# A change to a kernel

A Trainium2 kernel in raw Bass. Each change is traced through the code before it is run; then its result is given, and at the end why.

## The inputs

From the reference program:

~~~python
kernel_name = 'mk_decoder_postln_d2_seqx_r4_bc47c2'
~~~

The reference program's inputs, by name, type and shape:

~~~text
x: float32 [8, 100, 256]
ctx_1024: float32 [8, 361, 256]
mask_Bx1xSxS2_ik1: int32 [8, 1, 100, 361]
L0_attn_Wa_w: float32 [64, 256]
L0_attn_Wa_b: float32 [64]
L0_attn_B_w: float32 [64, 256]
L0_attn_C_w: float32 [256, 64]
L0_attn_D_w: float32 [256, 256]
L0_xattn_Wq: float32 [256, 256]
L0_xattn_bq: float32 [256]
L0_xattn_Wk: float32 [256, 256]
L0_xattn_bk: float32 [256]
L0_xattn_Wv: float32 [256, 256]
L0_xattn_bv: float32 [256]
L0_xattn_Wo: float32 [256, 256]
L0_xattn_bo: float32 [256]
L0_ffn_gate_w: float32 [8, 256]
L0_ffn_expert_w: float32 [8, 256, 256]
L0_ffn_expert_b: float32 [8, 256]
L0_ffn_combine_w: float32 [256, 256]
L1_attn_norm_w: float32 [4, 256]
L1_attn_W_in: float32 [4, 1024, 256]
L1_attn_conv_w: float32 [4, 512, 4]
L1_attn_conv_b: float32 [4, 512]
L1_attn_W_x: float32 [4, 96, 512]
L1_attn_W_dt: float32 [4, 512, 64]
L1_attn_b_dt: float32 [4, 512]
L1_attn_A_log: float32 [4, 512, 16]
L1_attn_D: float32 [4, 512]
L1_attn_W_out: float32 [4, 256, 512]
L1_xattn_Wq: float32 [256, 256]
L1_xattn_bq: float32 [256]
L1_xattn_Wk: float32 [256, 256]
L1_xattn_bk: float32 [256]
L1_xattn_Wv: float32 [256, 256]
L1_xattn_bv: float32 [256]
L1_xattn_Wo: float32 [256, 256]
L1_xattn_bo: float32 [256]
L1_ffn_clip_x: float32 [1]
L1_ffn_clip_down: float32 [1]
L1_ffn_w_gate: float32 [704, 256]
L1_ffn_w_up: float32 [704, 256]
L1_ffn_w_down: float32 [256, 704]
~~~

## The kernel

This version passes the check below. Parts that the changes do not touch are left out, as marked.

~~~python
from contextlib import ExitStack
import concourse.bass as bass
from concourse import mybir
ALU = mybir.AluOpType
ACT = mybir.ActivationFunctionType
F32 = mybir.dt.float32
BF16 = mybir.dt.bfloat16
I32 = mybir.dt.int32
AX = mybir.AxisListType
RMAX = bass.bass_isa.ReduceOp.max
B, S, D = 8, 100, 256
SK = 361
T = B * S
P = 128
KD = D // P
NST = 64
# ... lines 17 to 23 left out
RK, NS, DC = 64, 16, 4
G = 2
GB = B // G
GT = GB * S
I = 704
IC = 8
IP = I // IC
QMAX = 127.0
# ... lines 32 to 34 left out
ROUND = 12582912.0
# ... lines 36 to 111 left out
def wait(eng, sem, value):
    if isinstance(value, int) and value <= 0:
        return
    eng.wait_ge(sem, value)
class Steps:
    def __init__(self, eng, sem):
        self.eng, self.sem, self.n = eng, sem, 0
    def mark(self, ins):
        ins.then_inc(self.sem, 1)
        self.n += 1
# ... lines 122 to 126 left out
    def take(self, *shape, dtype=F32):
        n = 1
        for s in shape:
            n *= s
        words = n if dtype != BF16 else (n + 1) // 2
        a = self.t[:, self.at:self.at + words]
        self.at += words
        if dtype != F32:
            a = a.bitcast(dtype)
        if len(shape) == 2:
            a = a.rearrange("p (a b) -> p a b", a=shape[0])
        elif len(shape) == 3:
            a = a.rearrange("p (a b c) -> p a b c", a=shape[0], b=shape[1])
        elif len(shape) == 4:
            a = a.rearrange("p (a b c d) -> p a b c d", a=shape[0], b=shape[1], c=shape[2])
        return a
def decoder(nc, inp, out):
    ctx = ExitStack()
    with ctx:
        def sem(name):
            return ctx.enter_context(nc.semaphore(name))
        def sb(name, shape, dt=F32):
            return ctx.enter_context(nc.sbuf_tensor(name, shape, dt))
        ps = ctx.enter_context(nc.psum_tensor("ps", [P, 8, 512], F32))
        psf = ps[:, :, :].rearrange("p k n -> p (k n)")
        x_tok = sb("x_tok", [S, B, D])
        xm = sb("xm", [S, B, D])
        ident = sb("ident", [P, P])
        identb = sb("identb", [P, P], BF16)
        cst = sb("cst", [P, 4])
        ones_row = sb("ones_row", [1, P])
        wq, wk, wv = (sb(n, [P, KD, D]) for n in ("wq", "wk", "wv"))
        wo = sb("wo", [P, 4, D])
# ... lines 160 to 166 stand in the diff
        kT = front.take(2, KD, SK)
        vv = front.take(2, KC * H, 32)
        qm = front.take(2, 2 * KD, S)
# ... lines 170 to 173 left out
        zt = front.take(2, D)
        x2 = front.take(2, D)
        x1 = front.take(2, D)
# ... lines 177 to 183 left out
        xT0 = front.take(KD, T)
        hst = front.take(T)
        dec = front.take(T)
        wa, wb = front.take(KD, NST), front.take(KD, NST)
        cw_, dw_ = front.take(D), front.take(KD, D)
# ... lines 189 to 206 left out
        xc = mam.take(G, CD, GT)
        sz = mam.take(G, CD, GT)
        y2 = mam.take(CD, GT)
        ut = Region(arena, mam.at).take(CD, GT)
        htok = mam.take(GB, D)
# ... lines 212 to 225 left out
        ffn = Region(arena, attn_end)
        wg_f, wu_f = ffn.take(IC, D), ffn.take(IC, D)
        wd_f = ffn.take(KD, I)
        wg_q, wu_q = ffn.take(IC, D, dtype=BF16), ffn.take(IC, D, dtype=BF16)
        wd_q = ffn.take(KD, I, dtype=BF16)
        wgT, wuT = ffn.take(KD, I, dtype=BF16), ffn.take(KD, I, dtype=BF16)
        wdT = ffn.take(IC, D, dtype=BF16)
        xT5 = ffn.take(KD, T)
        xqT = ffn.take(KD, T, dtype=BF16)
        hh = ffn.take(IC, T)
        hq = ffn.take(IC, T, dtype=BF16)
        sil = ffn.take(2, GT)
# ... lines 238 to 245 stand in the diff
        consts = sem("consts")
        dve_steps, act_steps, pool_steps = sem("dve_steps"), sem("act_steps"), sem("pool_steps")
        n_stat, n_step, n_root = sem("n_stat"), sem("n_step"), sem("n_root")
        ab_full, dec_ready, h_ready, y_full, z1_ready, xt_full, xt_ready, xo_ready = (sem(n) for n in (
            "ab_full", "dec_ready", "h_ready", "y_full", "z1_ready", "xt_full", "xt_ready", "xo_ready"))
        z1_out = sem("z1_out")
        hstat = sb("hstat", [P, 2, 5, QUAD])
        anyv = sb("anyv", [P, 4])
        astep, vstep = Steps(nc.scalar, act_steps), Steps(nc.vector, dve_steps)
# ... lines 255 to 260 stand in the diff
        def fin(g, at):
            k, r = divmod(g - at, H)
            return (k - 1,) if r == 0 and 0 <= k - 1 < B else ()
# ... lines 264 to 267 left out
        class Attn:
# ... lines 269 to 326 left out
            def wait_free(self, eng, b, name):
                wait(eng, self.prod_free[self.place[b, name] % 3], self.place[b, name] // 3)
# ... lines 329 to 335 left out
        def load_attn(sp, layer):
            for dst, name in ((wq, "Wq"), (wk, "Wk"), (wv, "Wv"), (wo, "Wo"), (bq, "bq"), (bk, "bk")):
                sp.dma_start(dst[:], inp[f"L{layer}_{name}"]).then_inc(ld_attn, 16)
            sp.dma_start(bvb[:, :], inp[f"L{layer}_bv"].to_broadcast([P, D])).then_inc(ld_attn, 16)
            sp.dma_start(bob[:, :], inp[f"L{layer}_bo"].to_broadcast([S, D])).then_inc(ld_attn, 16)
# ... lines 341 to 351 left out
        def step(ins):
            vstep.mark(ins)
            vstep.settle()
        class Norms:
# ... lines 356 to 385 stand in the diff
        held = sb("held", [1, 1])
        a_bias = sem("a_bias")
        def table(act, which):
            act.add_instruction(mybir.InstLoadActFuncSet(
                name=nc.get_next_instruction_name(), act_func_set_id=which, engine=mybir.EngineType.Activation))
        def mm(outp, lhsT, rhs, first, last):
            return nc.tensor.matmul(outp, lhsT, rhs, start=first, stop=last)
        def pe_k(pe, a, b, par, c):
# ... lines 394 to 399 left out
            for k in range(KD):
                last = mm(o, wk[:, k, c * P:(c + 1) * P], ctxT[:, par, k], k == 0, k == KD - 1)
            last.then_inc(a.prod_full, 1)
        def pe_v(pe, a, b, par, kc):
# ... lines 404 to 406 left out
            for k in range(KD):
                last = mm(o, ctxT[:, par, k, kc * P:kc * P + rows(kc)], wv[:, k, :], k == 0, k == KD - 1)
# ... lines 409 to 421 left out
        def pe_scores(pe, a, n):
# ... lines 423 to 429 left out
            wait(pe, a.exp_ready, n * QUAD)
# ... lines 431 to 448 left out
        def pe_values(pe, a, n):
# ... lines 450 to 452 left out
            if qd == 0:
                wait(pe, a.cT_ready, b)
# ... lines 455 to 460 left out
        def pe_sums(pe, a, b):
            pe.wait_ge(a.cT_ready, b + 1)
            a.wait_free(pe, b, "SM")
            mm(ps[:, a.bank(b, "SM"), 0:4 * S], spread, cT[:, b % 2], True, True).then_inc(a.prod_full, 1)
        def pe_o(pe, a, b, par):
# ... lines 466 to 470 left out
            for qd in range(4):
                last = mm(ps[0:S, a.bank(b, "O"), 0:D], cT[:, par, qd * S:(qd + 1) * S], wo[:, qd, :], qd == 0, qd == 3)
            last.then_inc(a.prod_full, 1)
        def pe_turn(pe, a, b, name, src):
            a.wait_free(pe, b, name)
            for k in range(KD):
                last = nc.tensor.transpose(ps[:, a.bank(b, name), k * S:(k + 1) * S], src[:, k * P:(k + 1) * P],
                                           ident[0:S, 0:S])
            last.then_inc(a.prod_full, 1)
        def pe_logits(pe, a, b, par):
            a.wait_read(pe, b, "XT")
            a.wait_free(pe, b, "LG")
            for k in range(KD):
                last = mm(ps[0:S, a.bank(b, "LG"), 0:E], x2T[:, par, k * S:(k + 1) * S], gatew[:, k], k == 0, k == KD - 1)
            last.then_inc(a.prod_full, 1)
        def pe_experts(pe, a, b, par, j):
# ... lines 487 to 491 left out
            for k in range(KD):
                mm(o, x2T[:, par, k * S:(k + 1) * S], exw[:, k, j * 2 * D:(j + 1) * 2 * D], k == 0, False)
            mm(o, ones3[0:65, :], exb3[0:65, j * 2 * D:(j + 1) * 2 * D], False, True).then_inc(a.prod_full, 1)
        def pe_combine(pe, a, b, par):
            a.wait_read(pe, b, "MT")
            a.wait_free(pe, b, "CM")
# ... lines 498 to 505 stand in the diff
                        pe_scores(pe, a, n)
                    if has_quad(n - 2):
                        pe_values(pe, a, n - 2)
# ... lines 509 to 536 left out
                else:
                    for b in pre(g, AT["1XT"]):
                        pe.wait_ge(a.in_ready, b + 1)
                        pe_turn(pe, a, b, "XT", x1[0:S, b % 2])
# ... lines 541 to 548 left out
                        pe.wait_ge(a.x_ready, b + 1)
                        pe_turn(pe, a, b, "FT", x2[0:S, b % 2])
        def pe_xt(pe, b):
            pe.wait_ge(z1_out, b + 1)
# ... lines 553 to 561 stand in the diff
            n = f"K{c}"
            act.wait_ge(a.prod_full, a.full(b, n))
            if c == 0:
                wait(act, a.s_full, (b - 1) * QUADS)
            nc.scalar.activation(kT[:, par, c], ps[:, a.bank(b, n), 0:SK], ACT.Identity,
                                 bias=bk[:, c:c + 1], scale=1.0).then_inc(a.freed(b, n), 1)
        def act_exp(act, a, v):
            n, i = divmod(v, QUAD)
            act.wait_ge(a.max_ready, 2 * n + i // 2 + 1)
            nc.scalar.activation(es[0:S, v % 8, 0:SK], ps[0:S, i, 0:SK], ACT.Exp,
                                 bias=hstat[0:S, n % 2, 0, i:i + 1], scale=1.0,
                                 accum_out=hstat[0:S, n % 2, 1, i:i + 1]).then_inc(a.exp_ready, 1)
        def act_probs(act, a, n, r):
            b, qd = divmod(n, QUADS)
            name = f"T{qd}{r}"
            act.wait_ge(a.prod_full, a.full(b, name))
            wait(act, a.av_full, n - 1)
            nc.scalar.activation(aT[:, n % 2, r * QUAD * S:(r + 1) * QUAD * S], ps[:, a.bank(b, name), 0:QUAD * S],
                                 ACT.Copy).then_inc(a.freed(b, name), 1)
# ... lines 581 to 588 stand in the diff
                if i and has_quad(n - 1):
                    act_probs(act, a, n - 1, i - 1)
                for c in range(KD):
                    for b in pre(g, AT["Kc"][c]):
                        act_k(act, a, b, b % 2, c)
                for b in fin(g, AT["C"]):
                    act.wait_ge(a.av_full, (b + 1) * QUADS)
                    nc.scalar.activation(cT[:, b % 2], ps[:, 4, 0:4 * S], ACT.Copy).then_inc(a.cT_ready, 1)
                if a.layer == 0:
                    for b in fin(g, AT["XT"]):
                        act_turn(act, a, b, "XT", x2T[:, b % 2])
                    for b in fin(g, AT["LG"]):
                        st = stat[0:S, b % 2]
                        act.wait_ge(a.lg_ready, b + 1)
                        nc.scalar.activation(probs[0:S, b % 2], ps[0:S, a.bank(b, "LG"), 0:E], ACT.Exp,
                                             bias=st[:, 12:13], scale=1.0,
                                             accum_out=st[:, 13:14]).then_inc(a.freed(b, "LG"), 1)
                    for j in range(E // 2):
                        for b in fin(g, AT["E"][j]):
                            act.wait_ge(a.prod_full, a.full(b, f"E{j}"))
                            wait(act, a.so_free, b * 4 + j - 1)
                            nc.scalar.activation(so[0:S, j % 2], ps[0:S, a.bank(b, f"E{j}"), :], ACT.Tanh,
                                                 scale=0.5).then_inc(a.th_ready, 1)
                    for b in fin(g, AT["MT"]):
                        act_turn(act, a, b, "MT", mxT[:, b % 2], 0.5)
                else:
                    for b in pre(g, AT["1XTc"]):
                        act_turn(act, a, b, "XT", x2T[:, b % 2])
                    if g == H * B + 8:
                        act_ffn_weights(act)
                    for b in fin(g, AT["1FTc"]):
                        act.wait_ge(a.prod_full, a.full(b, "FT"))
                        nc.scalar.activation(xT5[:, :, b * S:(b + 1) * S],
                                             ps[:, a.bank(b, "FT"), 0:KD * S].rearrange("p (k t) -> p k t", k=KD),
                                             ACT.Copy).then_inc(a.freed(b, "FT"), 1)
# ... lines 624 to 630 stand in the diff
            for j in range(i, i + k):
                e = es[0:S, (n * QUAD + j) % 8, 0:SK]
                rs = hstat[0:S, n % 2, 2, j:j + 1]
                ready = a.prob_ready[j // 2]
                nc.gpsimd.tensor_scalar(e, e, rs, 1.0, ALU.mult, ALU.mult).then_inc(ready, 1)
        def pool_attn(pool, a):
            for g in STEPS:
                n, i = divmod(g, QUAD)
                if a.layer == 1 and i == 0 and has_quad(n - 1):
                    pool_scale(pool, a, n - 1, 0, 4)
                if a.layer == 0:
                    for at in ("N1", "N2"):
                        for b in fin(g, AT[at]):
                            norm_root(pool, b % 2)
                else:
                    for b in pre(g, AT["1x"]):
                        norm_root(pool, b % 2)
                    for b in pre(g, AT["1xe"]):
                        pool.wait_ge(a.in_ready, b + 1)
                        nc.gpsimd.tensor_tensor(x_tok[:, b, :], x1[0:S, b % 2], bob[:, :], ALU.add).then_inc(xo2, 1)
                    for b in fin(g, AT["1N"]):
                        norm_root(pool, b % 2)
        def pool_bias_parts(pool):
            G_ = nc.gpsimd
            def cast(n, r0, r1):
                G_.tensor_scalar(exb3[r0:r1, :], exb[r0:r1, :], 1.0, 1.0, ALU.mult, ALU.mult).then_inc(a_bias, 1)
                pool.wait_ge(a_bias, n)
            def left(n, r0, r1):
                G_.tensor_tensor(exb[r0:r1, :], exb[r0:r1, :], exb3[r0:r1, :], ALU.subtract).then_inc(a_bias, 1)
                pool.wait_ge(a_bias, n)
            G_.memset(ones3[0:65, :], 0.0).then_inc(a_bias, 1)
            for k, r in enumerate((0, 32, 64)):
                pool.wait_ge(a_bias, k + 1)
                G_.memset(ones3[r:r + 1, :], 1.0).then_inc(a_bias, 1)
# ... lines 665 to 672 left out
        def pool_front(pool):
            for b in range(B):
                norm_root(pool, b % 2)
            pool.wait_ge(ld_attn, 16 * N_ATTN)
            for b in range(B):
                pool.wait_ge(xt_full, b + 1)
                nc.gpsimd.tensor_tensor(x_tok[:, b, :], x_tok[:, b, :], bob[:, :], ALU.add).then_inc(xo_ready, 1)
# ... lines 680 to 684 left out
        def dve_v(dve, a, b, par, kc):
# ... lines 686 to 688 left out
            if kc == 0:
                wait(dve, a.av_full, (b - 1) * QUADS)
            nc.vector.tensor_tensor(vv[0:r, par, kc * H:(kc + 1) * H, 0:DK],
                                    ps[0:r, a.bank(b, n), 0:D].rearrange("p (h d) -> p h d", h=H),
                                    bvb[0:r, :].rearrange("p (h d) -> p h d", h=H), ALU.add).then_inc(a.freed(b, n), 1)
# ... lines 694 to 702 left out
        def dve_scale(dve, a, n, i, k):
            dve.wait_ge(a.exp_ready, n * QUAD + i + k)
            st = hstat[0:S, n % 2]
# ... lines 706 to 737 left out
        def dve_gates(dve, a, b, par):
            st = stat[0:S, par]
# ... lines 740 to 743 left out
            pj = pr.rearrange("p (o j) -> p o j", o=1).to_broadcast([S, E, E])
            pe_ = pr.rearrange("p (e o) -> p e o", o=1).to_broadcast([S, E, E])
            vstep.mark(nc.vector.tensor_tensor(cmp1[0:S], pj, pe_, ALU.is_gt))
            step(nc.vector.tensor_tensor(cmp2[0:S], pj, pe_, ALU.is_equal))
            step(nc.vector.tensor_tensor(cmp2[0:S], cmp2[0:S], ltri[0:S], ALU.mult))
            step(nc.vector.tensor_tensor(cmp1[0:S], cmp1[0:S], cmp2[0:S], ALU.add))
            step(nc.vector.tensor_reduce(st[:, 16:24], cmp1[0:S], AX.X, ALU.add))
            step(nc.vector.scalar_tensor_tensor(pr, st[:, 16:24], float(TOP), pr, ALU.is_lt, ALU.mult))
        def dve_mix(dve, a, b, par, j):
            m, pr = mx[0:S, par], probs[0:S, par]
            dve.wait_ge(a.th_ready, b * 4 + j + 1)
            nc.vector.scalar_tensor_tensor(so[0:S, j % 2], so[0:S, j % 2], 1.0, ps[0:S, a.bank(b, f"E{j}"), :],
                                           ALU.add, ALU.mult).then_inc(a.freed(b, f"E{j}"), 1)
            a.wait_read(dve, b, f"E{j}")
            for e in (2 * j, 2 * j + 1):
                src = so[0:S, j % 2, (e % 2) * D:(e % 2 + 1) * D]
                if e == 0:
                    step(nc.vector.tensor_scalar(m, src, pr[:, 0:1], None, ALU.mult))
                    continue
                ins = nc.vector.scalar_tensor_tensor(m, src, pr[:, e:e + 1], m, ALU.mult, ALU.add)
                if e % 2:
                    ins.then_inc(a.so_free, 1)
                    dve.wait_ge(a.so_free, b * 4 + j + 1)
                else:
                    step(ins)
        def dve_resid(dve, a, b):
            z = zt[0:S, b % 2]
            dve.wait_ge(a.prod_full, a.full(b, "O"))
            if a.layer == 1:
                dve.wait_ge(xo2, b + 1)
            nc.vector.tensor_tensor(z, ps[0:S, a.bank(b, "O"), 0:D], x_tok[:, b, :],
# ... lines 775 to 783 stand in the diff
                        dve_mask(dve, a, b, b % 2)
                for kc in range(KC):
                    for b in pre(g, AT["Vc"][kc]):
                        dve_v(dve, a, b, b % 2, kc)
                if a.layer == 0:
# ... lines 789 to 794 left out
                    for b in fin(g, AT["N1e"]):
                        norm_end(dve, b % 2, zt[0:S, b % 2], x2[0:S, b % 2], a.x_ready)
                    for b in fin(g, AT["LG"]):
                        dve.wait_ge(a.prod_full, a.full(b, "LG"))
                        V.tensor_reduce(stat[0:S, b % 2, 12:13], ps[0:S, a.bank(b, "LG"), 0:E], AX.X, ALU.max,
                                        negate=True).then_inc(a.lg_ready, 1)
                    for b in fin(g, AT["G"]):
# ... lines 802 to 805 left out
                    for b in fin(g, AT["N2"]):
                        z = zt[0:S, b % 2]
                        dve.wait_ge(a.prod_full, a.full(b, "CM"))
                        V.tensor_tensor(z, ps[0:S, a.bank(b, "CM"), 0:D], x2[0:S, b % 2],
                                        ALU.add).then_inc(a.freed(b, "CM"), 1)
                        a.wait_read(dve, b, "CM")
                        norm_start(b % 2, z)
                    for b in fin(g, AT["N2e"]):
                        norm_end(dve, b % 2, zt[0:S, b % 2], x_tok[:, b, :], a.y_ready)
                        dve.wait_ge(a.y_ready, b + 1)
                        V.tensor_copy(xm[:, b, :], x_tok[:, b, :]).then_inc(a.out_ready, 1)
                else:
# ... lines 818 to 834 left out
                    if g == H * (B - 1) + 10:
                        step(V.memset(onesf[:, :], 1.0))
                        vstep.mark(V.tensor_scalar(dgs[:, 0], ident[:, :], sd[:, 0:1], None, ALU.mult))
                        V.tensor_scalar(dgs[:, 1], ident[:, :], sd[:, 1:2], None, ALU.mult).then_inc(f_diag, 1)
                    for b in fin(g, AT["1A"]):
# ... lines 840 to 842 left out
                        V.tensor_copy(x_tok[:, b, :], x2[0:S, b % 2]).then_inc(a.out_ready, 1)
# ... lines 844 to 869 left out
        def p_free(eng, m, n):
            wait(eng, m_free[place[m, n] % 2], place[m, n] // 2)
# ... lines 872 to 905 left out
        def sp_rows_in(sp, m, g, nq):
# ... lines 907 to 910 left out
            for which, dst in ((0, bbc), (1, cbc)):
                src = bc_dram[g, which, nq * SEGMENT:(nq + 1) * SEGMENT, :].rearrange("(o r) t -> o (r t)", o=1)
                sp.dma_start(dst[:, nq], src.to_broadcast([P, SEGMENT * GT])).then_inc(m_bcin[nq], 16)
# ... lines 914 to 942 left out
        def pm_in(pe, m, e):
            if e == 0:
                pe.wait_ge(ld_w, 80 * (m // G + 1))
# ... lines 946 to 958 left out
        def pm_dt(pe, m, c):
# ... lines 960 to 963 left out
            mm(ps[:, p_bank(m, n), 0:GT], w_dt[0:RK, c * P:(c + 1) * P], dbc[0:RK, :], True, True).then_inc(m_full, 1)
        def pm_reduce(pe, unit):
            m, u = divmod(unit, UNITS)
            c, nq = divmod(u, NQ)
            if nq == 0:
                wait(pe, m_y2, CD * m + c - 1)
# ... lines 970 to 973 left out
            if nq == NQ - 1:
                pe.wait_ge(m_skip, m // G + 1)
                last = mm(ps[:, 4 + c % 2, 0:GT], dgd[:, c], xc[:, m % G, c], False, True)
            last.then_inc(m_red, 1)
        def pm_out(pe, m):
            pe.wait_ge(ld_wo, 16 * (m // G + 1))
# ... lines 980 to 1017 left out
        def am_square(act, m, g):
# ... lines 1019 to 1022 left out
            wait(act, m_delta, CD * m)
# ... lines 1024 to 1029 left out
            nc.scalar.activation(msq[0:S, 8:12], msq[0:S, 4:8], ACT.Exp, scale=-0.5).then_inc(m_rs, 1)
# ... lines 1031 to 1035 left out
        def am_turned(act, m):
            act.wait_ge(ld_w, 80 * (m // G + 1))
            for k in range(KD):
                n = f"T{k}"
                p_full(act, m, n)
                nc.scalar.activation(hT[:, k], ps[:, p_bank(m, n), 0:GT], ACT.Identity,
                                     scale=nw[:, k:k + 1]).then_inc(p_done(m, n), 1)
        def am_conv(act, m, g, c):
            n = f"X{c}"
            p_full(act, m, n)
            nc.scalar.activation(xc[:, g, c], ps[:, p_bank(m, n), 0:GT], ACT.Identity, bias=cvb[:, c:c + 1],
                                 scale=cvw[:, DC * c + DC - 1:DC * c + DC]).then_inc(m_acc, 1)
# ... lines 1048 to 1058 left out
        def am_dbc(act, m):
            p_full(act, m, "DB")
            wait(act, m_bcout, 16 * m)
            nc.scalar.activation(dbc[0:RK + 2 * NS, :], ps[0:RK + 2 * NS, p_bank(m, "DB"), 0:GT],
                                 ACT.Copy).then_inc(p_done(m, "DB"), 1)
        def am_soft(act, m, g, c):
# ... lines 1065 to 1068 left out
            nc.scalar.activation(ut[:, c], src, ACT.Abs, bias=bdt[:, c:c + 1], scale=1.0).then_inc(p_done(m, n), 1)
# ... lines 1070 to 1073 left out
        def am_sum(act, g):
            astep.settle()
            nc.scalar.activation(dx[:, g], ut[:, :, :], ACT.Identity, bias=cst[:, 1:2], scale=1.0).then_inc(m_sum, 1)
# ... lines 1077 to 1084 left out
        def am_skip(act, m, l):
            act.wait_ge(ld_w, 80 * (l + 1))
            wait(act, m_red, UNITS * m)
# ... lines 1088 to 1168 left out
        def gm_rstd(pool, m):
# ... lines 1170 to 1172 left out
            nc.gpsimd.tensor_scalar(t, s[:, 0:4], 1.0 / D, LN_EPS, ALU.mult, ALU.add).then_inc(m_rstd, 1)
# ... lines 1174 to 1177 left out
            nc.gpsimd.tensor_scalar(tmp, tmp, -0.5, 1.5, ALU.mult, ALU.add).then_inc(m_rstd, 1)
# ... lines 1179 to 1183 left out
        def gm_delta(pool, m, g, c):
            pool.wait_ge(m_soft, m + 1)
            nc.gpsimd.tensor_tensor(delta[:, g, c], delta[:, g, c], ut[:, c], ALU.add).then_inc(m_delta, 1)
# ... lines 1187 to 1189 left out
            nc.gpsimd.memset(delta[:, g, c].rearrange("p (b t) -> p b t", b=GB)[:, :, 0:1], RESET).then_inc(m_first, 1)
        def gm_bx(pool, unit):
# ... lines 1192 to 1195 left out
            wait(pool, m_scan, 2 * (unit - BX + 1))
# ... lines 1197 to 1233 left out
        def vm_conv(dve, m, g, c0):
            dve.wait_ge(m_acc, CD * m + c0 + 2)
            for s in range(1, DC):
                for c in (c0, c0 + 1):
# ... lines 1238 to 1241 left out
                    ins = nc.vector.scalar_tensor_tensor(a3, x3, cvw[:, k:k + 1], a3, ALU.mult, ALU.add)
                    if s < DC - 1:
                        vstep.mark(ins)
                    else:
                        ins.then_inc(p_done(m, n), 1)
# ... lines 1247 to 1256 left out
        def vm_unit(dve, unit):
            nq = unit % NQ
            wait(dve, m_red, unit - HS + 1)
            dve.wait_ge(m_bx, unit + 1)
            for h in range(2):
# ... lines 1262 to 1266 left out
                if on_dve(unit):
                    nc.vector.tensor_tensor_scan(a, a, bx[:, unit % BX, w], 0.0, ALU.mult, ALU.add).then_inc(m_scan, 1)
                    dve.wait_ge(m_scan, k + 1)
                    nc.vector.tensor_tensor(y, a, cbc[:, nq, w], ALU.mult).then_inc(m_cmd, 1)
                else:
                    nc.vector.tensor_tensor_scan(y, a, bx[:, unit % BX, w], 0.0, ALU.mult, ALU.add).then_inc(m_scan, 1)
# ... lines 1273 to 1280 left out
        def vm_resid(dve, m, g):
            for b in range(GB):
# ... lines 1283 to 1285 left out
                ins = nc.vector.tensor_tensor(x, x, ps[0:S, p_bank(m, n), (b % 2) * D:(b % 2 + 1) * D], ALU.add)
                if b % 2:
                    ins.then_inc(p_done(m, n), 1)
        def mam_dve(dve):
# ... lines 1290 to 1294 left out
            for m in range(ROUNDS):
                g = m % G
# ... lines 1297 to 1316 left out
        axm = sb("axm", [P, B])
        xo2 = sem("xo2")
        def attn1_sync(sp):
# ... lines 1320 to 1323 left out
            for dst, name in ((wg_f[0:IP], "w_gate"), (wu_f[0:IP], "w_up"), (wd_f, "w_down")):
                sp.dma_start(dst, inp[name]).then_inc(ld_ffn, 16)
            sp.dma_start(clip[:, :], inp["clip"].to_broadcast([P, 2])).then_inc(ld_ffn, 16)
# ... lines 1327 to 1333 stand in the diff
            a = attn[1]
            pe.wait_ge(ld_attn, 2 * 16 * N_ATTN)
            out_read_wait(pe, ROUNDS - 1)
            pe_attn(pe, a)
        def attn1_act(act):
            act_attn(act, attn[1])
# ... lines 1340 to 1345 left out
        def dve_mask(dve, a, b, par):
            dve.wait_ge(a.ctx_in[par], 16 * b + 16 * (2 - par))
            v = vm[0:S, par]
            vstep.mark(nc.vector.tensor_scalar(v, mk[0:S, par], 0.0, None, ALU.is_equal))
            vstep.settle()
            vstep.mark(nc.vector.tensor_reduce(anyv[0:S, 2 + par:3 + par], v, AX.X, ALU.min))
            vstep.settle()
            vstep.mark(nc.vector.tensor_scalar(anyv[0:S, par:par + 1], anyv[0:S, 2 + par:3 + par], -1.0, 1.0,
                                               ALU.mult, ALU.add))
            nc.vector.tensor_scalar(mb[0:S, par, 0:SK], v, MASKED, None, ALU.mult).then_inc(a.mask_ready, 1)
            dve.wait_ge(a.mask_ready, b + 1)
        def attn1_dve(dve):
            a = attn[1]
            dve.wait_ge(m_zero, 2)
            dve_attn(dve, a)
# ... lines 1361 to 1366 stand in the diff
        FU = G * IC
        sg, su = wsc[0:IP, 0:8], wsc[0:IP, 8:16]
        rg, ru = wsc[0:IP, 16:24], wsc[0:IP, 24:32]
        sd, rd = wsc[:, 32:34], wsc[:, 34:36]
# ... lines 1371 to 1377 stand in the diff
                for k in range(KD):
                    o = ps[:, 2 * t + k, :].bitcast(BF16)
                    for c in range(IC):
                        last = nc.tensor.transpose(o[:, c * IP:(c + 1) * IP], q[0:IP, c, k * P:(k + 1) * P],
                                                   identb[0:IP, 0:IP])
                    last.then_inc(f_wt, 1)
            pe.wait_ge(f_wq, 6)
            for half in range(2):
                pe.wait_ge(f_wtc, half + 1)
                o = ps[0:IP, half, :].bitcast(BF16)
                for c in range(4):
                    for k in range(KD):
                        last = nc.tensor.transpose(o[:, c * D + k * P:c * D + (k + 1) * P],
# ... lines 1391 to 1407 stand in the diff
                    for k in range(KD):
# ... lines 1409 to 1416 stand in the diff
                              c == 0, c == IC - 1)
                last.then_inc(f_down, 1)
        def act_ffn_weights(act):
# ... lines 1420 to 1423 left out
            for half in range(2):
                act.wait_ge(f_wt, 5 + half)
                nc.scalar.activation(wdT[0:IP, 4 * half:4 * half + 4].rearrange("p c d -> p (c d)"),
                                     ps[0:IP, half, :].bitcast(BF16), ACT.Copy).then_inc(f_wtc, 1)
        def ffn_act(act):
# ... lines 1429 to 1450 stand in the diff
            f, q, scale, inv, n = ((wg_f[0:IP], wg_q[0:IP], sg, rg, IC), (wu_f[0:IP], wu_q[0:IP], su, ru, IC),
                                   (wd_f, wd_q, sd, rd, KD))[w]
            if part == 0:
                if w == 0:
                    dve.wait_ge(ld_ffn, 16 * 4)
                step(V.tensor_reduce(scale, f, AX.X, ALU.max, apply_absolute_value=True))
                step(V.tensor_scalar(scale, scale, 1.0 / QMAX, None, ALU.mult))
                step(V.reciprocal(inv, scale))
                return
            for c in range((part - 1) * n // 2, part * n // 2):
                vstep.mark(V.tensor_scalar(f[:, c], f[:, c], inv[:, c:c + 1], ROUND, ALU.mult, ALU.add))
            h = slice((part - 1) * n // 2, part * n // 2)
# ... lines 1463 to 1488 stand in the diff
                dve.wait_ge(f_sil, n + 1)
                V.scalar_tensor_tensor(h, ps[0:IP, 2 + n % 2, 0:GT], su[:, c:c + 1], sil[0:IP, n % 2], ALU.mult,
                                       ALU.mult).then_inc(f_h, 1)
                dve.wait_ge(f_h, n + 1)
# ... lines 1493 to 1523 stand in the diff
            sp.dma_start(xT0[:, :, :], inp["xT"]).then_inc(ld_ssm, 16)
            for dst, name in ((wa, "WaT"), (wb, "BwT"), (wab[0:NST, :], "Wab"), (cw_[0:NST, :], "CwT"), (dw_, "DwT")):
                sp.dma_start(dst, inp[name]).then_inc(ld_ssm, 16)
            sp.dma_start(x_tok[:, :, :], inp["x_tok"]).then_inc(ld_ssm, 16)
# ... lines 1528 to 1531 left out
            sp.dma_start(exb[0:65, :], inp["exb"].to_broadcast([65, E * D])).then_inc(ld_moe, 16)
# ... lines 1533 to 1538 left out
        def _(pe):
            pe.wait_ge(ld_ssm, 16 * 7)
            for g in range(G):
                t = slice(g * GT, (g + 1) * GT)
                for j, w in enumerate((wa, wb)):
                    for k in range(KD):
# ... lines 1545 to 1568 stand in the diff
        @block.scalar
        def _(act):
            a = attn[0]
            act.wait_ge(ld_ssm, 16 * 7)
            act.wait_ge(consts, N_CONST)
            for g in range(G):
                act.wait_ge(ab_full, g + 1)
                nc.scalar.activation(
# ... lines 1577 to 1587 stand in the diff
        @block.gpsimd
        def _(pool):
            z = nc.gpsimd.memset
            z(ident[:, :], 0.0).then_inc(pool_steps, 1)
# ... lines 1592 to 1594 left out
            for m in (ident, identb):
# ... lines 1596 to 1599 left out
            z(cst[:, 0:1], LN_EPS).then_inc(consts, 1)
            z(cst[:, 1:2], 1.0).then_inc(consts, 1)
            z(cst[:, 2:3], 1.5).then_inc(consts, 1)
            z(ones_row[:, :], 1.0).then_inc(consts, 1)
            z(dec[0:NST, :], 0.0).then_inc(consts, 1)
# ... lines 1605 to 1608 left out
            z(cst[:, 3:4], -0.5).then_inc(consts, 1)
# ... lines 1610 to 1622 left out
        def _(dve):
            a = attn[0]
            dve.wait_ge(consts, N_CONST)
            step(nc.vector.tensor_reduce(head_rows[:, :], head8[:, :].rearrange("p (i e) -> p e i", e=2), AX.X, ALU.add))
            for g in range(G):
                dve.wait_ge(dec_ready, g + 1)
                t = slice(g * GT, (g + 1) * GT)
                nc.vector.tensor_tensor_scan(hst[0:NST, t], dec[0:NST, t], ps[0:NST, 2 * g + 1, 0:GT], 0.0,
                                             ALU.mult, ALU.add).then_inc(h_ready, 1)
            dve.wait_ge(ld_ssm, 16 * 7)
# ... lines 1633 to 1647 stand in the diff
def kernel(**inputs):
    import numpy as np
    import concourse.bacc as bacc
    from concourse.bass_utils import run_bass_kernel_spmd
# ... lines 1652 to 1661 left out
    lay = {
        "xT": chunked(a["x"].reshape(T, D).T),
        "x_tok": a["x"].transpose(1, 0, 2),
        "WaT": chunked(a["L0_attn_Wa_w"].T), "BwT": chunked(a["L0_attn_B_w"].T),
        "Wab": a["L0_attn_Wa_b"].reshape(NST, 1), "CwT": a["L0_attn_C_w"].T, "DwT": chunked(a["L0_attn_D_w"].T),
# ... lines 1667 to 1706 left out
~~~

## The check

Each version is built for the chip and then run in the instruction-level simulator with its race detector on. The run must end, and the outputs must be finite and agree with the reference within bounds. A version can fail by a data race, a semaphore race, a deadlock, NaN or inf, wrong values, a read of memory that it has not written, or a refusal by the build. The simulator fills memory that was never written with NaN and refuses most reads of bytes that still belong to an earlier tile.

## Change 1, to the kernel above

~~~diff
--- before.py
+++ after.py
@@ -160,7 +160,7 @@
         bq, bk = sb("bq", [P, KD]), sb("bk", [P, KD])
         bvb, bob = sb("bvb", [P, D]), sb("bob", [S, D])
         head8, head_rows = sb("head8", [P, H // KD]), sb("head_rows", [P, 2])
-        stat = sb("stat", [P, 2, 24])
+        stat = sb("stat", [P, 4, 24])
         WORDS = 45400
         arena = sb("arena", [P, WORDS])
         front = Region(arena)
@@ -238,8 +238,8 @@
         wsc = ffn.take(64)
         dgs = ffn.take(KD, P)
         sdb = ffn.take(D)
-        fo = ffn.take(2, D)
-        ffn.take(1)
+        fo = ffn.take(4, D)
+        onesf = ffn.take(S)
         assert ffn.at <= WORDS
         bc_dram = nc.dram_tensor("bc_scratch", (G, 2, NS, GT), F32)
         ld_ssm, ld_attn, ld_moe, ld_ffn = (sem(n) for n in ("ld_ssm", "ld_attn", "ld_moe", "ld_ffn"))
@@ -255,6 +255,7 @@
         N_CONST = 17
         N_ATTN, N_MOE = 8, 4
         STEPS = range(-H, H * (B + 1) + 6)
+        EARLY, REST = STEPS[:5], STEPS[5:]
         def pre(g, at):
             k, r = divmod(g - at, H)
             return (k + 1,) if r == 0 and 0 <= k + 1 < B else ()
@@ -356,30 +357,35 @@
             def __init__(self):
                 self.begun = self.rooted = self.ended = 0
         norms = Norms()
-        def norm_start(par, z):
+        def norm_start(par, z, whole=True):
             V = nc.vector
             st = stat[0:S, par]
             step(V.bn_stats(st[:, 0:6], z))
             V.memset(held[0:1, 0:1], 0.0)
-            V.bn_aggr(st[:, 6:8], st[:, 0:6]).then_inc(n_stat, 1)
-            norms.begun += 1
-        def norm_root(pool, par):
+            ins = V.bn_aggr(st[:, 6:8], st[:, 0:6])
+            if whole:
+                ins.then_inc(n_stat, 1)
+                norms.begun += 1
+            else:
+                vstep.mark(ins)
+        def norm_root(pool, par, many=1):
             G_ = nc.gpsimd
-            st = stat[0:S, par]
-            var, v, y, t = (st[:, k:k + 1] for k in (7, 8, 9, 10))
+            st = stat[0:S, par:par + many]
+            var, v, y, t = (st[:, :, k:k + 1] for k in (7, 8, 9, 10))
             n = norms.rooted = norms.rooted + 1
             def mark(ins, k):
                 ins.then_inc(n_step, 1)
                 pool.wait_ge(n_step, 5 * (n - 1) + k)
             pool.wait_ge(n_stat, n)
             mark(G_.tensor_scalar(v, var, LN_EPS, 1.0, ALU.add, ALU.mult), 1)
-            mark(G_.tensor_tensor(y, v, cst[0:S, 3:4], ALU.pow), 2)
+            mark(G_.tensor_tensor(y, v, cst[0:S, 3:4].rearrange("p (o a) -> p o a", o=1).to_broadcast([S, many, 1]),
+                                  ALU.pow), 2)
             mark(G_.tensor_tensor(t, y, y, ALU.mult), 3)
             mark(G_.tensor_tensor(t, t, v, ALU.mult), 4)
             mark(G_.tensor_scalar(t, t, -0.5, 1.5, ALU.mult, ALU.add), 5)
             G_.tensor_tensor(y, y, t, ALU.mult).then_inc(n_root, 1)
-        def norm_end(dve, par, z, dst, done):
-            norms.ended += 1
+        def norm_end(dve, par, z, dst, done, again=False):
+            norms.ended += not again
             st = stat[0:S, par]
             dve.wait_ge(n_root, norms.ended)
             nc.vector.tensor_scalar(dst, z, st[:, 6:7], st[:, 9:10], ALU.subtract, ALU.mult).then_inc(done, 1)
@@ -498,8 +504,8 @@
             for k in range(KD):
                 last = mm(ps[0:S, a.bank(b, "CM"), 0:D], mxT[:, par, k * S:(k + 1) * S], cmw[:, k, :], k == 0, k == KD - 1)
             last.then_inc(a.prod_full, 1)
-        def pe_attn(pe, a):
-            for g in STEPS:
+        def pe_attn(pe, a, steps=STEPS):
+            for g in steps:
                 n, i = divmod(g, QUAD)
                 if i == 0:
                     if has_quad(n):
@@ -553,9 +559,10 @@
             if b >= 2:
                 pe.wait_ge(xt_ready, b - 1)
             elif b == 0:
+                pe.wait_ge(h_ready, G)
                 pe.wait_ge(consts, N_CONST)
             for k in range(KD):
-                last = nc.tensor.transpose(ps[:, 6 + b % 2, k * S:(k + 1) * S], x_tok[:, b, k * P:(k + 1) * P],
+                last = nc.tensor.transpose(ps[:, 2 + b % 2, k * S:(k + 1) * S], x_tok[:, b, k * P:(k + 1) * P],
                                            ident[0:S, 0:S])
             last.then_inc(xt_full, 1)
         def act_k(act, a, b, par, c):
@@ -581,8 +588,8 @@
         def act_turn(act, a, b, name, dst, scale=1.0):
             act.wait_ge(a.prod_full, a.full(b, name))
             nc.scalar.activation(dst, ps[:, a.bank(b, name), 0:KD * S], ACT.Copy, scale=scale).then_inc(a.freed(b, name), 1)
-        def act_attn(act, a):
-            for g in STEPS:
+        def act_attn(act, a, steps=STEPS):
+            for g in steps:
                 n, i = divmod(g, QUAD)
                 if has_head(g):
                     act_exp(act, a, g)
@@ -624,7 +631,7 @@
         def act_xt(act, b):
             act.wait_ge(xt_full, b + 1)
             nc.scalar.activation(qT_in[:, :, b * S:(b + 1) * S],
-                                 ps[:, 6 + b % 2, 0:KD * S].rearrange("p (k t) -> p k t", k=KD),
+                                 ps[:, 2 + b % 2, 0:KD * S].rearrange("p (k t) -> p k t", k=KD),
                                  ACT.Copy).then_inc(xt_ready, 1)
         def pool_scale(pool, a, n, i, k):
             pool.wait_ge(a.rs_ready, n + 1)
@@ -775,9 +782,9 @@
                                     ALU.add).then_inc(a.freed(b, "O"), 1)
             a.wait_read(dve, b, "O")
             norm_start(b % 2, z)
-        def dve_attn(dve, a):
+        def dve_attn(dve, a, steps=STEPS):
             V = nc.vector
-            for g in STEPS:
+            for g in steps:
                 dve_quad(dve, a, g)
                 if a.layer == 1:
                     for b in pre(g, 2):
@@ -1327,7 +1334,7 @@
             ctx_rest(sp, a)
             for b in range(B):
                 sp.wait_ge(f_out, b + 1)
-                sp.dma_start(out[b], fo[0:S, b % 2]).then_inc(f_stored[b % 2], 16)
+                sp.dma_start(out[b], fo[0:S, b % 4]).then_inc(f_stored[b % 2], 16)
             for par in range(2):
                 sp.wait_ge(f_stored[par], 16 * B // 2)
         def attn1_pe(pe):
@@ -1361,6 +1368,7 @@
         clip = sb("clip", [P, 2])
         f_sig, f_wq, f_wt, f_wtc, f_amax, f_amaxed, f_xq = (sem(n) for n in (
             "f_sig", "f_wq", "f_wt", "f_wtc", "f_amax", "f_amaxed", "f_xq"))
+        f_turned, f_top, f_xr, f_sg = (sem(n) for n in ("f_turned", "f_top", "f_xr", "f_sg"))
         f_gu, f_sil, f_h, f_r1, f_r2, f_hq = (sem(n) for n in ("f_gu", "f_sil", "f_h", "f_r1", "f_r2", "f_hq"))
         f_diag, f_sdb, f_sdr, f_down, f_z, f_out = (sem(n) for n in ("f_diag", "f_sdb", "f_sdr", "f_down", "f_z", "f_out"))
         f_stored = [sem("f_stored0"), sem("f_stored1")]
@@ -1371,7 +1379,8 @@
         sx, rx, shx, rhx = (wsc[:, k:k + 1] for k in (36, 37, 38, 39))
         amx_in, amx_out = wsc[:, 40:42], wsc[:, 42:44]
         hmx = wsc[0:IP, 44:60]
-        onesf = sb("onesf", [P, S])
+        unround, top = wsc[:, 60:61], wsc[0:1, 61:63]
+        zs = (zt[0:S, 0], zt[0:S, 1], x1[0:S, 0], x1[0:S, 1])
         def pe_ffn_weights(pe):
             for t, (q, name) in enumerate(((wg_q, 1), (wu_q, 2))):
                 pe.wait_ge(f_wq, 2 * name)
@@ -1391,17 +1400,24 @@
                                                    wd_q[:, k, (4 * half + c) * IP:(4 * half + c + 1) * IP],
                                                    identb[:, :])
                 last.then_inc(f_wt, 1)
+        def pe_peak(pe, k):
+            pe.wait_ge(f_amax, k + 1)
+            nc.tensor.transpose(ps[0:1, 7, 0:P], amx_in[:, k:k + 1], ident[:, :]).then_inc(f_turned, 1)
+            pe.wait_ge(f_top, k + 1)
+            mm(ps[:, 7, P:P + 1], ones_row[:, :], top[:, k:k + 1], True, True).then_inc(f_amaxed, 1)
         def ffn_pe(pe):
             pe.wait_ge(attn[1].out_ready, B)
             attn[1].wait_read(pe, B - 1, "FT")
+            pe_peak(pe, 0)
             pe.wait_ge(f_diag, 1)
             for k in range(KD):
                 last = mm(ps[0:S, 6, k * P:(k + 1) * P], onesf[:, :], dgs[:, k], True, True)
             last.then_inc(f_sdb, 1)
             pe.wait_ge(f_wtc, 6)
-            pe.wait_ge(f_xq, 1)
             for n in range(FU):
                 g, c = divmod(n, IC)
+                if c == 0:
+                    pe.wait_ge(f_xq, g + 1)
                 wait(pe, f_sil, n - 1)
                 wait(pe, f_h, n - 1)
                 for w, bank in ((wgT, n % 2), (wuT, 2 + n % 2)):
@@ -1409,8 +1425,10 @@
                         last = mm(ps[0:IP, bank, 0:GT], w[:, k, c * IP:(c + 1) * IP],
                                   xqT[:, k, g * GT:(g + 1) * GT], k == 0, k == KD - 1)
                 last.then_inc(f_gu, 1)
-            pe.wait_ge(f_hq, IC)
+            pe_peak(pe, 1)
             for b in range(B):
+                if b % GB == 0:
+                    pe.wait_ge(f_hq, IC * (b // GB + 1))
                 wait(pe, f_z, b - 1)
                 for c in range(IC):
                     last = mm(ps[0:S, 4 + b % 2, 0:D], hq[0:IP, c, b * S:(b + 1) * S], wdT[0:IP, c, :],
@@ -1429,22 +1447,31 @@
             act.wait_ge(ld_ffn, 16 * 4)
             nc.scalar.activation(clip[:, :], clip[:, :], ACT.Sigmoid).then_inc(f_sig, 1)
             table(act, SET_SILU)
-            act.wait_ge(f_xq, 1)
+            for g in range(G):
+                act.wait_ge(f_xr, g + 1)
+                nc.scalar.activation(xqT[:, :, g * GT:(g + 1) * GT], xT5[:, :, g * GT:(g + 1) * GT], ACT.Identity,
+                                     bias=unround, scale=1.0).then_inc(f_xq, 1)
+            act.wait_ge(f_sg, 1)
             for n in range(FU):
                 act.wait_ge(f_gu, n + 1)
                 wait(act, f_h, n - 1)
                 nc.scalar.activation(sil[0:IP, n % 2], ps[0:IP, n % 2, 0:GT], ACT.Silu,
                                      scale=sg[:, n % IC:n % IC + 1]).then_inc(f_sil, 1)
+            for n in range(FU):
+                g, c = divmod(n, IC)
+                t = slice(g * GT, (g + 1) * GT)
+                act.wait_ge(f_r2, n + 1)
+                nc.scalar.activation(hq[0:IP, c, t], hh[0:IP, c, t], ACT.Identity, bias=unround[0:IP],
+                                     scale=1.0).then_inc(f_hq, 1)
         def ffn_pool(pool):
-            for k in range(2):
-                pool.wait_ge(f_amax, k + 1)
-                nc.gpsimd.partition_all_reduce(amx_out[:, k:k + 1], amx_in[:, k:k + 1], P, RMAX).then_inc(f_amaxed, 1)
-            for c in range(IC):
-                pool.wait_ge(f_r1, c + 1)
-                nc.gpsimd.tensor_scalar(hh[0:IP, c], hh[0:IP, c], ROUND + QMAX, ROUND - QMAX - 1, ALU.min,
+            for n in range(FU):
+                g, c = divmod(n, IC)
+                t = slice(g * GT, (g + 1) * GT)
+                pool.wait_ge(f_r1, n + 1)
+                nc.gpsimd.tensor_scalar(hh[0:IP, c, t], hh[0:IP, c, t], ROUND + QMAX, ROUND - QMAX - 1, ALU.min,
                                         ALU.max).then_inc(f_r2, 1)
-            for b in range(B):
-                norm_root(pool, b % 2)
+            for p in range(B // 2):
+                norm_root(pool, 2 * (p % 2), 2)
         def quantise_weight(dve, part):
             V = nc.vector
             w, part = divmod(part, 3)
@@ -1463,26 +1490,30 @@
             vstep.settle()
             step(V.tensor_scalar(f[:, h], f[:, h], ROUND + QMAX, ROUND - QMAX - 1, ALU.min, ALU.max))
             V.tensor_scalar(q[:, h], f[:, h], -ROUND, None, ALU.add).then_inc(f_wq, 1)
+        def dve_peak(dve, k):
+            dve.wait_ge(f_turned, k + 1)
+            nc.vector.tensor_reduce(top[:, k:k + 1], ps[0:1, 7, 0:P], AX.X, ALU.max).then_inc(f_top, 1)
         def activation_scale(dve, k, scale, inv):
             dve.wait_ge(f_amaxed, k + 1)
             dve.wait_ge(f_sig, 1)
-            step(nc.vector.scalar_tensor_tensor(scale, amx_out[:, k:k + 1], 1.0 / QMAX, clip[:, k:k + 1], ALU.mult,
+            step(nc.vector.scalar_tensor_tensor(scale, ps[:, 7, P:P + 1], 1.0 / QMAX, clip[:, k:k + 1], ALU.mult,
                                                 ALU.mult))
             step(nc.vector.reciprocal(inv, scale))
         def ffn_dve(dve):
             V = nc.vector
             step(V.memset(amx_in, 0.0))
-            step(V.tensor_reduce(amx_in[0:S, 0:1], axm[0:S, :], AX.X, ALU.max))
-            V.tensor_copy(fo[0:S, 0, 0:1], amx_in[0:S, 0:1]).then_inc(f_amax, 1)
+            step(V.memset(unround, -ROUND))
+            V.tensor_reduce(amx_in[0:S, 0:1], axm[0:S, :], AX.X, ALU.max).then_inc(f_amax, 1)
+            dve_peak(dve, 0)
             activation_scale(dve, 0, sx, rx)
             attn[1].wait_read(dve, B - 1, "FT")
-            step(V.tensor_scalar(xT5, xT5, rx, ROUND, ALU.mult, ALU.add))
-            step(V.tensor_scalar(xT5, xT5, ROUND + QMAX, ROUND - QMAX - 1, ALU.min, ALU.max))
-            vstep.mark(V.tensor_scalar(xqT, xT5, -ROUND, None, ALU.add))
-            vstep.mark(V.tensor_scalar(sg, sg, sx[0:IP], None, ALU.mult))
+            for g in range(G):
+                x = xT5[:, :, g * GT:(g + 1) * GT]
+                step(V.tensor_scalar(x, x, rx, ROUND, ALU.mult, ALU.add))
+                V.tensor_scalar(x, x, ROUND + QMAX, ROUND - QMAX - 1, ALU.min, ALU.max).then_inc(f_xr, 1)
+            vstep.mark(V.tensor_scalar(su, su, sx[0:IP], None, ALU.mult))
+            V.tensor_scalar(sg, sg, sx[0:IP], None, ALU.mult).then_inc(f_sg, 1)
             vstep.settle()
-            V.tensor_scalar(su, su, sx[0:IP], None, ALU.mult).then_inc(f_xq, 1)
-            dve.wait_ge(f_xq, 1)
             for n in range(FU):
                 g, c = divmod(n, IC)
                 h = hh[0:IP, c, g * GT:(g + 1) * GT]
@@ -1493,31 +1524,31 @@
                 vstep.mark(V.tensor_reduce(hmx[:, n:n + 1], h, AX.X, ALU.max, apply_absolute_value=True))
             vstep.settle()
             V.tensor_reduce(amx_in[0:IP, 1:2], hmx, AX.X, ALU.max).then_inc(f_amax, 1)
+            dve_peak(dve, 1)
             activation_scale(dve, 1, shx, rhx)
-            for c in range(IC):
-                V.tensor_scalar(hh[0:IP, c], hh[0:IP, c], rhx[0:IP], ROUND, ALU.mult, ALU.add).then_inc(f_r1, 1)
-                if c:
-                    dve.wait_ge(f_r2, c)
-                    V.tensor_scalar(hq[0:IP, c - 1], hh[0:IP, c - 1], -ROUND, None, ALU.add).then_inc(f_hq, 1)
-            dve.wait_ge(f_r2, IC)
-            V.tensor_scalar(hq[0:IP, IC - 1], hh[0:IP, IC - 1], -ROUND, None, ALU.add).then_inc(f_hq, 1)
+            for n in range(FU):
+                g, c = divmod(n, IC)
+                h = hh[0:IP, c, g * GT:(g + 1) * GT]
+                V.tensor_scalar(h, h, rhx[0:IP], ROUND, ALU.mult, ALU.add).then_inc(f_r1, 1)
             dve.wait_ge(f_sdb, 1)
             step(V.tensor_scalar(sdb[0:S, :], ps[0:S, 6, 0:D], shx[0:S], None, ALU.mult))
             for b in range(B):
-                z = zt[0:S, b % 2]
+                z = zs[b % 4]
                 dve.wait_ge(f_down, b + 1)
-                wait(dve, f_out, b - 1)
+                wait(dve, f_out, b - 3)
                 V.tensor_tensor(z, ps[0:S, 4 + b % 2, 0:D], sdb[0:S, :], ALU.mult).then_inc(f_z, 1)
                 dve.wait_ge(f_z, b + 1)
                 step(V.tensor_tensor(z, z, x_tok[:, b, :], ALU.add))
-                norm_start(b % 2, z)
-                if b:
-                    ffn_out(dve, b - 1)
+                norm_start(b % 4, z, b % 2 == 1)
+                if b % 2 and b > 1:
+                    ffn_out(dve, b - 3)
+                    ffn_out(dve, b - 2)
+            ffn_out(dve, B - 2)
             ffn_out(dve, B - 1)
         def ffn_out(dve, b):
-            if b >= 2:
-                dve.wait_ge(f_stored[b % 2], 16 * (b // 2))
-            norm_end(dve, b % 2, zt[0:S, b % 2], fo[0:S, b % 2], f_out)
+            if b >= 4:
+                dve.wait_ge(f_stored[b % 2], 16 * (b // 2 - 1))
+            norm_end(dve, b % 4, zs[b % 4], fo[0:S, b % 4], f_out, b % 2 == 1)
         block = ctx.enter_context(nc.Block())
         @block.sync
         def _(sp):
@@ -1545,24 +1576,26 @@
                         last = mm(ps[0:NST, 2 * g + j, 0:GT], w[:, k, :], xT0[:, k, t], k == 0, k == KD - 1)
                 last.then_inc(ab_full, 1)
             for b in range(B):
-                if b % GB == 0:
-                    pe.wait_ge(h_ready, b // GB + 1)
+                if b == 0:
+                    pe.wait_ge(h_ready, 1)
                 if b >= 2:
                     pe.wait_ge(z1_ready, b - 1)
                 t = slice(b * S, (b + 1) * S)
-                o = ps[0:S, 4 + b % 2, 0:D]
-                mm(o, hst[0:NST, t], cw_[0:NST, :], True, False)
+                o = ps[0:S, b % 2, 0:D]
                 for k in range(KD):
-                    last = mm(o, xT0[:, k, t], dw_[:, k, :], False, k == KD - 1)
-                last.then_inc(y_full, 1)
-                if b:
-                    pe_xt(pe, b - 1)
-            pe_xt(pe, B - 1)
+                    mm(o, xT0[:, k, t], dw_[:, k, :], k == 0, False)
+                pe.wait_ge(h_ready, b // GB + 1)
+                mm(o, hst[0:NST, t], cw_[0:NST, :], False, True).then_inc(y_full, 1)
+                if b >= 2:
+                    pe_xt(pe, b - 2)
             a = attn[0]
             pe.wait_ge(ld_attn, 16 * N_ATTN)
+            pe_attn(pe, a, EARLY)
+            pe_xt(pe, B - 2)
+            pe_xt(pe, B - 1)
             pe.wait_ge(ld_moe, 16 * N_MOE)
             pe.wait_ge(xt_ready, B)
-            pe_attn(pe, a)
+            pe_attn(pe, a, REST)
             mam_pe(pe)
             attn1_pe(pe)
             ffn_pe(pe)
@@ -1577,11 +1610,14 @@
                     dec[0:NST, g * GT:(g + 1) * GT].rearrange("p (b t) -> p b t", b=GB)[:, :, 1:S],
                     ps[0:NST, 2 * g, 0:GT].rearrange("p (b t) -> p b t", b=GB)[:, :, 1:S],
                     ACT.Sigmoid, bias=wab[0:NST, 0:1], scale=1.0).then_inc(dec_ready, 1)
-            for b in range(B):
+            for b in range(B - 2):
                 act_xt(act, b)
             act.wait_ge(ld_attn, 16 * N_ATTN)
+            act_attn(act, a, EARLY)
+            for b in range(B - 2, B):
+                act_xt(act, b)
             table(act, SET_EXP_TANH)
-            act_attn(act, a)
+            act_attn(act, a, REST)
             mam_act(act)
             attn1_act(act)
             ffn_act(act)
@@ -1633,15 +1669,17 @@
             for b in range(B):
                 z = zt[0:S, b % 2]
                 dve.wait_ge(y_full, b + 1)
-                nc.vector.tensor_tensor(z, ps[0:S, 4 + b % 2, 0:D], x_tok[:, b, :], ALU.add).then_inc(z1_ready, 1)
+                wait(dve, z1_out, b - 1)
+                nc.vector.tensor_tensor(z, ps[0:S, b % 2, 0:D], x_tok[:, b, :], ALU.add).then_inc(z1_ready, 1)
                 dve.wait_ge(z1_ready, b + 1)
                 norm_start(b % 2, z)
                 if b:
                     norm_end(dve, 1 - b % 2, zt[0:S, 1 - b % 2], x_tok[:, b - 1, :], z1_out)
+            dve.wait_ge(ld_attn, 16 * N_ATTN)
+            dve_attn(dve, a, EARLY)
             norm_end(dve, 1, zt[0:S, 1], x_tok[:, B - 1, :], z1_out)
-            dve.wait_ge(ld_attn, 16 * N_ATTN)
             dve.wait_ge(xo_ready, B)
-            dve_attn(dve, a)
+            dve_attn(dve, a, REST)
             mam_dve(dve)
             attn1_dve(dve)
             ffn_dve(dve)
~~~

### Trace

1. The hunks in order.
- `stat` grows to four slots.
- `fo` goes to four slots, and `onesf` moves into the arena.
- `STEPS` is split into `EARLY` (5 steps) and `REST`.
- `norm_start`, `norm_root` and `norm_end` gain pairing.
- `pe_attn`, `act_attn` and `dve_attn` take `steps`.
- `pe_xt`/`act_xt` move from banks 6/7 to 2/3.
- SP stores `fo[b % 4]`, still on `f_stored[b % 2]`.
- New semaphores `f_turned`, `f_top`, `f_xr`, `f_sg`; new `unround`, `top`, `zs`.
- `pe_peak`/`dve_peak` replace the Pool all-reduce through bank 7.
- `xqT` and `hq` are now written by ACT.
- The FFN tail runs norms in pairs; `ffn_out` waits differ.
- The front moves y to banks 0/1 and puts early attention before the last turns.

2. Front banks. Banks 0..3 hold the a/b products. The y matmul for b=0 waits `h_ready` 1, which follows the scan of bank 1 and, through `dec_ready`, the sigmoid read of bank 0. For b=1 the same wait covers bank 1. XT in banks 2/3 waits `h_ready` G=2, which covers the g=1 readers. The y group starts with `k == 0` and ends with the `hst` matmul, preceded by `h_ready, b // GB + 1`; no other group intervenes in the bank. Closed.

3. Is there a cycle in the front? PE at b=2 runs `pe_xt(0)`, needing `z1_out` 1. DVE gives it in its b=1 trip, needing `y_full` 2, already issued. At b=7 PE runs `pe_xt(5)`, needing `z1_out` 6, given in DVE trip 6. Then PE, ACT and DVE all run EARLY. PE's `pe_xt(6)` needs `z1_out` 7 (DVE trip 7), and `pe_xt(7)` needs 8, given by the `norm_end` after DVE's EARLY. ACT turns 0..5, runs EARLY, then turns 6 and 7, the same order as PE. No cycle appears.

4. Does attention hit banks still being read? Scores in banks 0..3 begin at g=0, in REST. `xt_ready` 8 closes the ACT reads of banks 2/3, and `z1_out` 8 closes the DVE reads of banks 0/1. EARLY only meets `pre` positions 0..4 for b=0. The `AT` table is left out, so which products lie there is not shown. `ld_attn` is waited for by all three engines before EARLY.

5. Paired norms. For b=0 `bn_aggr` is marked on vstep; for b=1 `step(bn_stats)` settles that mark before the aggregate that increments `n_stat`. Pool then reads `stat[0:S, 0:2]`, and the exponent operand is [S,2,1], matching. `ended` rises on even b only, matching one `rooted` per pair. At b=4, `zs[0]` waits `f_out` 1; at b=7, `zs[3]` waits 4, and outputs 0..3 were issued by the end of trip 5. Slots close.

6. Peak path. `amx_in` is cleared over 128 partitions, reduced, then `f_amax` lets PE transpose [128,1] into `ps[0:1, 7, 0:128]`. DVE reduces to `top`; `f_top` lets PE write column 128 with a K=1 matmul from `ones_row`. `f_amaxed` gates the scale read, with one PSUM input and `clip` in SBUF. The second peak comes after the first scale was settled. Legal and ordered. Bank 7's earlier attention readers lie upstream of the last FT read that PE waits for.

7. Quantising. `unround` is settled before `f_xr`. ACT subtracts ROUND into `xqT` per half; PE waits `f_xq` g+1 at c=0. `sg` is covered by `f_sg` and `su` by the vstep settle. For `hq`, n runs g-major: DVE `f_r1`, Pool `f_r2`, ACT `f_hq` to 16; PE waits 8 at b=0 and 16 at b=4. No hole. `wsc` has 64 columns, so 60..62 fit.

8. Space. From `wg_f` to `onesf` the FFN region takes 25188 words, 611 more than before. `attn_end` is left out, so the sum against 45400 cannot be formed. `onesf` is filled by `step(V.memset(onesf[:, :], 1.0))` before `f_diag`, so it has a writer.

9. Output stores. SP runs `sp.wait_ge(f_out, b + 1)` and then stores `fo[0:S, b % 4]` with +16 on `f_stored[b % 2]`. It does not wait between stores. Semaphore 0 therefore gets stores 0, 2, 4, 6. Before, `ffn_out(2)` waited `f_stored[0] >= 16` before incrementing `f_out` to 3, so store 2 could be issued only after store 0 was complete.

10. Now `ffn_out(2)` has no store wait, since `b >= 4` is false. DVE runs `ffn_out(2)` and `ffn_out(3)` in trip 5, raising `f_out` to 4, and SP may issue store 2 while store 0 is still in flight. `ffn_out(4)` in trip 7 waits `f_stored[0] >= 16 * (4 // 2 - 1) = 16`. Can other increments than store 0's meet it? The Trainium skill's DMA page says a DMA's 16 counts come from engines that finish independently, and that two DMAs in flight sharing one semaphore can pass a wait early. Eight counts of store 0 and eight of store 2 would pass.

11. Does another edge order store 0 before store 2? `n_root`, `f_down` and `f_z` never see a store, and SP's first `f_stored` wait follows its loop. Both stores come from SP, but the DMA page says completion is not FIFO per issuing engine. Odd b has the same fault with stores 1 and 3 before `ffn_out(5)`. For b=6 the wait is 32, with stores 0, 2 and possibly 4 outstanding. Consequence: `fo[0]` may be overwritten while store 0 still reads it, but the ambiguous wait itself is the primary fault.

12. Forecast: the front, peak and paired norms appear closed. The fault is the wait on a semaphore shared by two unordered stores. The ambiguity is in the program on every schedule, while overwriting `fo` is its possible consequence. A semaphore race is the likely first report; the unseen arena total and the `AT` table leave some residue.

Verdict before the run: it fails with a semaphore race (chance of passing: 9 in 100).

### Result

The version failed with a semaphore race.

~~~text
SemaphoreRace: DVE (I-13306) waits for semaphore $223 f_stored0 >= 16, which can be met by SP (I-306) (incremented it to 16) and also by SP (I-310) (incremented it to 32): on hardware the wait may pass after either.
~~~

## Trying a fix

Step 10 found this fault. In the message, the wait of DVE I-13306 for f_stored0 >= 16 fits `ffn_out(4)`, and the increments to 16 and 32 by SP I-306 and I-310 fit stores 0 and 2. Each of the four `fo` slots needs its own count.

~~~diff
--- before.py
+++ after.py
@@ -1335,7 +1335,7 @@
             for b in range(B):
                 sp.wait_ge(f_out, b + 1)
-                sp.dma_start(out[b], fo[0:S, b % 4]).then_inc(f_stored[b % 2], 16)
-            for par in range(2):
-                sp.wait_ge(f_stored[par], 16 * B // 2)
+                sp.dma_start(out[b], fo[0:S, b % 4]).then_inc(f_stored[b % 4], 16)
+            for par in range(4):
+                sp.wait_ge(f_stored[par], 16 * B // 4)
         def attn1_pe(pe):
             a = attn[1]
@@ -1372,5 +1372,5 @@
         f_gu, f_sil, f_h, f_r1, f_r2, f_hq = (sem(n) for n in ("f_gu", "f_sil", "f_h", "f_r1", "f_r2", "f_hq"))
         f_diag, f_sdb, f_sdr, f_down, f_z, f_out = (sem(n) for n in ("f_diag", "f_sdb", "f_sdr", "f_down", "f_z", "f_out"))
-        f_stored = [sem("f_stored0"), sem("f_stored1")]
+        f_stored = [sem(f"f_stored{k}") for k in range(4)]
         FU = G * IC
         sg, su = wsc[0:IP, 0:8], wsc[0:IP, 8:16]
@@ -1548,5 +1548,5 @@
         def ffn_out(dve, b):
             if b >= 4:
-                dve.wait_ge(f_stored[b % 2], 16 * (b // 2 - 1))
+                dve.wait_ge(f_stored[b % 4], 16 * (b // 4))
             norm_end(dve, b % 4, zs[b % 4], fo[0:S, b % 4], f_out, b % 2 == 1)
         block = ctx.enter_context(nc.Block())
~~~

Each semaphore now counts two stores. `ffn_out(4)` to `ffn_out(7)` wait for 16, which only stores 0 to 3 can supply, because store b + 4 follows the `f_out` increment behind that wait. SP's last waits for 32 cover both stores of each slot. The patch adds two semaphores, which likely fit after number 223 of 256. A fault in the left-out `AT` table or an early product could still appear, but a pass is the likelier outcome. Chance of passing: 82 in 100.

The patched version passed the check.

The pass confirms that a semaphore for each `fo` slot closes the ambiguous wait, and that the two added semaphores, whose room the forecast could only call likely, fit the build; the patched version was not run on a chip. The patch cures the fault and gives up no overlap: all four slots and the paired norms stay. It mends the waits for the odd stores too. SP's end waits were sound before the patch, since 64 needs all four stores of each semaphore; they change only to match the new counts. No further place in the printed lines shows the slip.

## Why change 1 failed

The rule comes from the message and from the Trainium skill's DMA page: engines finish independently, so two DMAs in flight on one semaphore can pass a wait early. Before the change, the store wait in `ffn_out(2)` protected these lines: it came before the `f_out` increment that released store 2. On a chip `fo[0:S, 0]` could be overwritten while store 0 still reads it (not run).

The trace in hindsight. The forecast was right, and by the right cause. Steps 9 and 10 decided it, and step 11 ruled out another ordering edge. The result names only semaphore 0 at 16; the odd stores and the wait for 32 in step 11 follow from the code but are not in the message. Steps 4 and 8 left `AT` and `attn_end` open, and step 6 placed bank 7's earlier readers partly on left-out lines. The patched version passed with those parts unchanged, which settles them for this check, not for the chip.

To carry over. When a buffer rotation is deepened and its reuse wait starts later, count how many DMAs can now be in flight on each completion semaphore. A semaphore chosen by `b % 2` beside a buffer chosen by `b % 4` lets a wait count the wrong store, unless that store is ordered after the wait or after the completion of the stores that the wait counts.
